# Two-layer block: Toeplitz convolution, quantised gated FFN, cross-attention, top-32 gene gating

A Trainium2 kernel in raw Bass, and a series of changes to it. Each change is traced through the code, then its result is given.

Five engine programs share one block, and each walks a software pipeline over m in which every step is called with its own lag, so that step b belongs to batch b. Sync moves data between DRAM, scratch tensors and SBUF rings; the tensor engine fills PSUM banks such as `X5`, `X6` and `X7`, which the vector and scalar engines read. Gpsimd does elementwise work on SBUF. Counting semaphores order the engines: a step waits for the count of its batch, and reused buffers wait for the count of the batch that last used the slot. Banks are handed round in fixed turns through `x5_free`, `x6_free`, `x7_free` and `o_free`.

## The inputs

The reference program's inputs, by name, type and shape:

~~~text
x: float32 [16, 128, 256]
ctx_2048: float32 [16, 128, 256]
mask_Bx1x2048_fk1: float32 [16, 1, 256]
L0_xattn_ssm_kernel: float32 [16, 256]
L0_xattn_D: float32 [16]
L0_ffn_gate_w: float32 [1024, 256]
L0_ffn_gate_b: float32 [1024]
L0_ffn_val_w: float32 [1024, 256]
L0_ffn_val_b: float32 [1024]
L0_ffn_out_w: float32 [256, 1024]
L0_ffn_out_b: float32 [256]
L1_xattn_Wq: float32 [128, 128]
L1_xattn_bq: float32 [128]
L1_xattn_Wk: float32 [128, 128]
L1_xattn_bk: float32 [128]
L1_xattn_Wv: float32 [128, 128]
L1_xattn_bv: float32 [128]
L1_ffn_Wc: float32 [512, 256]
L1_ffn_temperature: float32 []
L1_ffn_genes: float32 [512, 32]
L1_ffn_Wd: float32 [256, 32]
L1_ffn_Wu: float32 [256, 32]
L1_ffn_norm_w: float32 [256]
L1_ffn_scale: float32 []
~~~

## The kernel

This version passes the check below. Parts that the changes do not touch are left out, as marked.

~~~python
from contextlib import ExitStack
import concourse.bass as bass
from concourse import mybir
F32 = mybir.dt.float32
BF16 = mybir.dt.bfloat16
U32 = mybir.dt.uint32
ALU = mybir.AluOpType
ACT = mybir.ActivationFunctionType
AX = mybir.AxisListType
P = 128
MAGIC = 12582912.0
LN_EPS = 1e-5
RMS_EPS = 1.1920928955078125e-07
NEG = 1000000.0
GONE = -1.0e30
TOPK = 32
PER = 8
GAMMA_AT = 7
def split3(eng, whole, rest, parts):
    eng.tensor_copy(parts[0], whole)
    eng.drain()
    eng.tensor_tensor(rest, whole, parts[0], ALU.subtract)
# ... lines 23 to 26 left out
def build(nc, a, out):
    B, C, L = a["x"].shape
    H, HD = a["ssm"].shape[0], C // a["ssm"].shape[0]
    HID = a["gate_w"].shape[0]
    G, GD = a["genes"].shape
    KL, KH, KG = L // P, HID // P, G // P
    QB, UNITS = B // 4, 4 * H
    NC = 4
    QK_SCALE = 1.0 / float(HD) ** 0.5
    TOEP_AT = (0, 2, 4, 8, 12, 16)
    SEQUENCES = [("x", 0), ("x", 1), ("ctx", 0), ("ctx", 1)] + [(kind, n) for n in range(2, B // 2) for kind in ("x", "ctx")]
    TERM_Q, TERM_K = (0, 0, 0, 1, 1, 2), (0, 1, 2, 0, 1, 0)
    NT = len(TERM_Q)
    GRP, HALF = H // 2, P // 2
    ROWS = HD * NT
    ROW_MASK, ROW_MAX = ROWS, ROWS + NT
    K_MAX, K_ALL = ROWS + NT, ROWS + NT + 3
    assert C == P and L == 2 * P and HD == 8 and K_ALL <= HALF and KG * GD == P
    scr_toep = nc.dram_tensor("scr_toep", [H, P + L], F32, kind="Internal").ap()
    scr_q = nc.dram_tensor("scr_q", [2, P, NT, L], BF16, kind="Internal").ap()
    scr_k = nc.dram_tensor("scr_k", [2, P, NT, L], BF16, kind="Internal").ap()
    scr_mask = nc.dram_tensor("scr_mask", [B, 2, NT, L], BF16, kind="Internal").ap()
    scr_o = nc.dram_tensor("scr_o", [2, H, HD + 1, L], F32, kind="Internal").ap()
    scr_r = nc.dram_tensor("scr_r", [2, H, L], F32, kind="Internal").ap()
    with ExitStack() as ctx:
        def sb(name, shape, dt=F32):
            return ctx.enter_context(nc.sbuf_tensor(name, shape, dt))
        def sem(name):
            return ctx.enter_context(nc.semaphore(name))
        pairs = [ctx.enter_context(nc.psum_tensor(f"pair{i}", [P, 1024], F32)) for i in range(2)]
        banks = [pair[:, 512 * i:512 * (i + 1)] for pair in pairs for i in range(2)]
        banks += [ctx.enter_context(nc.psum_tensor(f"bank{i}", [P, 512], F32)) for i in range(4, 8)]
# ... lines 59 to 131 left out
        KS = [sb(f"KS{k}", [P, GRP, L], BF16) for k in range(3)]
# ... lines 133 to 145 left out
        QS = ring(3, "w_raw", [P, GRP, L], BF16)
# ... lines 147 to 175 left out
        def s(name):
            if name not in made:
                made[name] = ctx.enter_context(nc.semaphore(name))
            return made[name]
        (MEAN1, VAR1, RSTD1, NM1, MEAN2, VAR2, RSTD2, NM2, MEAN3, VAR3, RSTD3, NM3, QX, SX, SG, KAPPA, QH, RH, SH, SO,
         NB, WS, RS, R0) = range(24)
        def col(b, n, m=1):
            return st[:, b % 2, n:n + m]
# ... lines 184 to 188 left out
        def live(b):
            return 0 <= b < B
        block = ctx.enter_context(nc.Block())
        @block.tensor
        def _(pe):
# ... lines 194 to 376 left out
            def maxima(b, g):
                if not live(b):
                    return
                if b == 0 and g == 0:
                    pe.wait_ge(s("w_T_taken"), 8)
                if g == 0:
                    pe.wait_ge(s(f"qs{b % 3}_loaded"), 16 * 8 * (b // 3 + 1))
                if b or g:
                    pe.wait_ge(s("max_free"), GRP * b + g)
                for th in range(KL):
                    for j in range(2):
                        rows, at = tops[j], 2 * L * j + th * L
                        mm = pe.matmul(M[:, at:at + L], QS[b % 3][rows, g, th * P:(th + 1) * P], KS[b % 3][rows, g, :],
                                       start=True, stop=True)
                mm.then_inc(s("max_ready"), 1)
# ... lines 392 to 406 left out
            def values(b, q):
                if not live(b):
                    return
                if q == 0:
                    pe.wait_ge(s("x7_free"), turn7["v", b])
                pe.wait_ge(s("scores_free"), GRP * b + 2 * q + 2)
                take_o("values", b, q)
# ... lines 414 to 443 left out
            def transpose_weights(b):
                if not live(b):
                    return
                pe.wait_ge(s("w_ready"), b + 1)
                take7("weights", b)
                for k in range(KG):
                    mm = pe.transpose(X7[:, k * P:(k + 1) * P], w_top[:, k * P:(k + 1) * P], ident[:])
                mm.then_inc(s("wT_filled"), 1)
            def expressed(b):
                if not live(b):
# ... lines 454 to 456 left out
                    mm = pe.matmul(X7[GD * k:GD * (k + 1), 0:P], genes[:, k, :], wT[:, k, :], start=True, stop=True)
                mm.then_inc(s("expr_filled"), 1)
            def down_up(b):
                if not live(b):
                    return
                take7("down_up", b)
                pe.matmul(X7[:], exprT[:], wduT[:], start=True, stop=True).then_inc(s("down_up_filled"), 1)
            for m in range(18):
                maxima(m - 7, 0)
                transpose_maxima(m - 8)
                gate(m - 2, 0)
                logits_product(m - 10)
                maxima(m - 7, 1)
# ... lines 470 to 549 left out
        def _(sp):
# ... lines 551 to 583 left out
            for n, w in enumerate((a["wq"], a["wk"], a["wv"])):
                sp.dma_start(small_raw[:, n, :], w).then_inc(s("small_in"), 16)
            sp.dma_start(wc_raw[:], a["wc"].rearrange("(k p) d -> p k d", p=P)).then_inc(s("small_in"), 16)
            for n, w in enumerate((a["wd"], a["wu"])):
                for r in range(KG):
                    sp.dma_start(wdu_raw[:, n, :, r, :], w.rearrange("(k p) g -> p k g", p=P)).then_inc(s("small_in"), 16)
            for k in range(KL):
                sp.dma_start(norm_cols[:, k:k + 1], a["norm_w"][k * P:(k + 1) * P].rearrange("(p o) -> p o", o=1)
                              ).then_inc(s("small_in"), 16)
            for n, src in enumerate((a["temperature"], a["scale"])):
                sp.dma_start(temp_scale[:, n:n + 1], bass.AP(src.tensor, 0, [[0, P], [1, 1]])).then_inc(s("small_in"), 16)
            sp.dma_start(out_b[:], bass.AP(a["out_b"].tensor, 0, [[0, P], [1, L]])).then_inc(s("small_in"), 16)
            for n, src in enumerate((a["bq"], a["bk"])):
                sp.dma_start(bqk[:, n:n + 1], src.rearrange("(p o) -> p o", o=1)).then_inc(s("small_in"), 16)
            sp.wait_ge(s("genes_clear"), 1)
            sp.dma_start(bv0[0:1, :], a["bv"].rearrange("(o n) -> o n", o=1)).then_inc(s("genes_in"), 16)
            sp.dma_start(genes[:], a["genes"].rearrange("(k p) c -> p k c", p=P)).then_inc(s("genes_in"), 16)
            sp.wait_ge(s("ones_ready"), 1)
            for k in range(3):
                for j in range(2):
                    sp.dma_start(KS[k][HALF * j + ROW_MAX:HALF * j + ROW_MAX + 3, :, :], one_rows[:]
                                 ).then_inc(s("ks_ones_in"), 16)
            sp.wait_ge(s("mask_parts_ready"), 1)
# ... lines 607 to 613 left out
            def load_bias_terms(m):
                if m != 0:
                    return
                sp.wait_ge(s("clear_sp"), 1)
                sp.wait_ge(s("bias_parts_ready"), 1)
                for r in range(NT):
                    for n in range(2):
                        sp.dma_start(b6[r:r + 1, HID * n:HID * (n + 1)], bias_parts[:, TERM_K[r], n, :]).then_inc(
                            s("b6_loaded"), 16)
            def load_denominator_masks(m):
                if m != 0:
                    return
                for h in range(H):
                    sp.dma_start(mask32_all[8 * h:8 * h + 8, :, :], a["mask"].rearrange("b o (r l) -> (o r) b l", l=32)
                                 ).then_inc(s("mask32_in"), 16)
            def load_x(b):
                if not live(b):
                    return
                if b >= 2:
                    sp.wait_ge(s("x7_free"), turn7["y", b - 2])
                sp.dma_start(x_b[b % 2][:], a["x"][b]).then_inc(s(f"x_b{b % 2}_loaded"), 16)
            def load_context(b):
                if not live(b):
                    return
                k = b % NC
                if 2 <= b < NC:
                    sp.wait_ge(s("w_int_ready"), 3)
                if b >= NC:
                    sp.wait_ge(s("v_bank_ready"), b - NC + 1)
                    sp.wait_ge(s("x6_free"), turn6["qk", b - NC])
                sp.dma_start(ctx_m[k], a["ctx"][b]).then_inc(s(f"ctx{k}_loaded"), 16)
                sp.dma_start(mask_b[k][:], bass.AP(a["mask"].tensor, b * L, [[0, P], [1, L]])).then_inc(
                    s(f"ctx{k}_loaded"), 16)
            def write_qk_parts(b):
                if not live(b):
                    return
                k = b % 2
                sp.wait_ge(s("qk_parts_ready"), b + 1)
                if b >= 2:
                    sp.wait_ge(s(f"qs{(b - 2) % 3}_loaded"), 16 * 8 * ((b - 2) // 3 + 1))
                first = 0
                for run in (3, 2, 1):
                    terms = slice(first, first + run)
                    sp.dma_start(scr_q[k, :, terms, :], qk_parts[k][:, TERM_Q[first], 0:1, :].broadcast_to([P, run, L])
                                 ).then_inc(s(f"parts{k}_written"), 16)
                    sp.dma_start(scr_k[k, :, terms, :], qk_parts[k][:, 0:run, 1, :]).then_inc(s(f"parts{k}_written"), 16)
                    first += run
            def load_stacked_qk(b):
                if not live(b):
                    return
                k, n = b % 2, b % 3
                loaded = s(f"qs{n}_loaded")
                if b >= 3:
                    sp.wait_ge(s("scores_ready"), GRP * (b - 2))
                if b == 0:
                    sp.wait_ge(s("mask_terms_written"), 16 * 6)
                    sp.wait_ge(s("ks_ones_in"), 96)
                at = b * (2 * NT * L)
                for j in range(2):
                    rows = slice(HALF * j + ROW_MASK, HALF * j + ROW_MASK + NT)
                    sp.dma_start(QS[n][rows, :, :], bass.AP(scr_mask.tensor, at, [[L, NT], [0, GRP], [1, L]])
                                 ).then_inc(loaded, 16)
                    sp.dma_start(KS[n][rows, :, :], bass.AP(scr_mask.tensor, at + NT * L, [[L, NT], [0, GRP], [1, L]])
                                 ).then_inc(loaded, 16)
                sp.wait_ge(s(f"parts{k}_written"), 16 * 6 * (b // 2 + 1))
                stacked = "(g j c) t l -> j (c t) g l"
                for j in range(2):
                    rows = slice(HALF * j, HALF * j + ROWS)
                    sp.dma_start(QS[n][rows, :, :], scr_q[k].rearrange(stacked, g=GRP, j=2)[j]).then_inc(loaded, 16)
                    sp.dma_start(KS[n][rows, :, :], scr_k[k].rearrange(stacked, g=GRP, j=2)[j]).then_inc(loaded, 16)
            def load_max_rows(b):
                if not live(b):
                    return
                sp.wait_ge(s("o_free"), turn_o["maxima", b])
                for j in range(2):
                    sp.dma_start(QS[b % 3][HALF * j + ROW_MAX:HALF * j + ROW_MAX + 3, :, :],
                                 nm_rows[3 * GRP * j:3 * GRP * (j + 1), :]).then_inc(s(f"max_rows{b % 2}_loaded"), 16)
            def write_attention(b):
                if not live(b):
                    return
                k = b % 2
                sp.wait_ge(s("o_free"), turn_o["values", b, 3])
                if b >= 2:
                    sp.wait_ge(s(f"o_nat{k}_loaded"), 32 * (b // 2))
                for jj in range(4):
                    sp.dma_start(scr_o[k].rearrange("(q j) d l -> j d q l", j=4)[jj],
                                 o_quad[32 * jj:32 * jj + HD + 1, :, :]).then_inc(s(f"o{k}_written"), 16)
            def load_attention(b):
                if not live(b):
                    return
                k = b % 2
                sp.wait_ge(s(f"o{k}_written"), 64 * (b // 2 + 1))
                if b >= 2:
                    sp.wait_ge(s(f"den{k}_written"), 16 * (b // 2))
                    sp.wait_ge(s("x3_ready"), b - 1)
                at = k * H * (HD + 1) * L + HD * L
                sp.dma_start(den32[k][:], bass.AP(scr_o.tensor, at, [[(HD + 1) * L, H], [32, L // 32], [1, 32]])
                             ).then_inc(s(f"den{k}_loaded"), 16)
                sp.dma_start(o_nat[k], scr_o[k, :, 0:HD, :]).then_inc(s(f"o_nat{k}_loaded"), 16)
            def write_inverses(b):
                if not live(b):
                    return
                k = b % 2
                sp.wait_ge(s("den_ready"), b + 1)
                sp.dma_start(scr_r[k].rearrange("h (r l) -> (h r) l", l=32), den32[k][:]).then_inc(s(f"den{k}_written"), 16)
            def spread_inverses(b):
                if not live(b):
                    return
                k = b % 2
                sp.wait_ge(s(f"den{k}_written"), 16 * (b // 2 + 1))
                sp.dma_start(o_den[k], bass.AP(scr_r.tensor, k * H * L, [[L, H], [0, HD], [1, L]])
                             ).then_inc(s(f"o_nat{k}_loaded"), 16)
            def write_result(b):
                if not live(b):
                    return
                sp.wait_ge(s("res_ready"), b + 1)
                sp.dma_start(out[b], res[b % 2][:]).then_inc(s(f"res{b % 2}_out"), 16)
            for m in range(18):
                write_attention(m - 10)
                load_bias_terms(m - 1)
                load_max_rows(m - 9)
                load_denominator_masks(m - 7)
                load_attention(m - 10)
                write_qk_parts(m - 7)
                write_inverses(m - 10)
                write_result(m - 14)
                spread_inverses(m - 10)
                load_stacked_qk(m - 7)
                load_context(m - 4)
                load_x(m)
            for m in range(18, B + 14):
                write_qk_parts(m - 7)
                write_attention(m - 10)
                load_max_rows(m - 9)
                load_attention(m - 10)
                write_inverses(m - 10)
                write_result(m - 14)
                load_context(m - 4)
                load_x(m)
                spread_inverses(m - 10)
                load_stacked_qk(m - 7)
            for k in range(2):
                sp.wait_ge(s(f"res{k}_out"), 16 * (B // 2))
        @block.gpsimd
        def _(pool):
            pool.memset(ident[:], 0.0)
            pool.memset(ident16[:], 0.0)
            pool.memset(half_neg[:], -0.5)
            pool.memset(neg_magic[:], -MAGIC)
            pool.drain()
            for m in (ident, ident16):
                pool.affine_select(out=m[:], in_=m[:], compare_op=ALU.not_equal, fill=1.0, base=0,
                                   pattern=[[-1, P]], channel_multiplier=1)
            pool.drain().then_inc(s("ident_ready"), 1)
            pool.memset(bv0[:], 0.0)
            pool.drain().then_inc(s("genes_clear"), 1)
            pool.wait_ge(s("toep_row_in"), 32)
            pool.tensor_tensor(toep_row[:, P:P + 1], toep_row[:, P:P + 1], d_col[:], ALU.add).then_inc(
                s("toep_row_ready"), 1)
            pool.memset(ones[:], 1.0)
            pool.memset(one_rows[:], 1.0)
            pool.drain().then_inc(s("ones_ready"), 1)
            for k in range(2):
                pool.memset(s6[k][:], 0.0)
            def rstd_quarter(q):
                batches = slice(QB * q, QB * (q + 1))
                pool.wait_ge(s("var_quarter_ready"), q + 1)
                pool.tensor_scalar(rstd_all[:, batches], mv_all[:, batches, 1], LN_EPS, 1.0, ALU.add, ALU.mult)
                pool.drain()
# ... lines 783 to 827 left out
            def later_products(m, j):
                u = H + PER * m + j
                if m >= 0 and u < UNITS:
                    products(u)
            for u in range(H):
# ... lines 833 to 843 left out
                if u == 13:
                    split_bias()
            def normalise(b, src, dst, mean, out_col, scale, add, done):
                pool.tensor_scalar(col(b, out_col), col(b, mean + 1), scale, add, ALU.mult, ALU.add)
                pool.tensor_scalar(col(b, out_col + 1), col(b, mean), -1.0, 1.0, ALU.mult, ALU.mult)
# ... lines 849 to 859 left out
            def add_output_bias(b):
                if not live(b):
                    return
                pool.wait_ge(s("x7_free"), turn7["y", b])
                if b >= 2:
                    pool.wait_ge(s("x5_free"), turn5["ffn", b - 2])
                pool.tensor_tensor(x1b[b % 2], x1[b % 2], out_b[:], ALU.add).then_inc(s("x1b_ready"), 1)
# ... lines 867 to 871 left out
            def scale_parts(b):
# ... lines 873 to 886 left out
                pool.drain()
                pool.tensor_tensor(s6[k][:, 5:6], col(b, R0), s6[k][:, 3:4], ALU.subtract).then_inc(s("s6_ready"), 1)
            def gate_times_value(b, half):
                if not live(b):
# ... lines 891 to 931 left out
            def add_attention(b):
# ... lines 933 to 937 left out
                pool.drain()
                pool.tensor_tensor(x3[b % 3], x2[:, b % 6, :], o_nat[k], ALU.add).then_inc(s("x3_ready"), 1)
            def normalise_x3(b):
                if not live(b):
                    return
                pool.wait_ge(s("var3_ready"), b + 1)
                normalise(b, x3[b % 3], xr[b % 3], MEAN3, RSTD3, 1.0 + RMS_EPS, RMS_EPS * LN_EPS, "xr_ready")
            def chosen_weights(b):
                if not live(b):
                    return
                pool.wait_ge(s("exs_ready"), b + 1)
                if b >= 1:
                    pool.wait_ge(s("wT_filled"), b)
                pool.tensor_tensor(w_top, e_all, e_left, ALU.subtract).then_inc(s("w_ready"), 1)
            def down_times_xr(b):
                if not live(b):
                    return
                pool.wait_ge(s("down_ready"), b + 1)
                if b >= 1:
                    pool.wait_ge(s("x7_free"), turn7["down_up", b - 1])
                pool.tensor_tensor(dx, down, xr[b % 3], ALU.mult).then_inc(s("dx_ready"), 1)
            def final_sum(b):
                if not live(b):
                    return
                pool.wait_ge(s("x7_free"), turn7["down_up", b])
                if b >= 2:
                    pool.wait_ge(s(f"res{b % 2}_out"), 16 * (b // 2))
                pool.tensor_tensor(res[b % 2][:], dxu, x3[b % 3], ALU.add).then_inc(s("res_ready"), 1)
            for m in range(18):
                final_sum(m - 12)
                later_products(m - 2, 0)
                add_output_bias(m - 2)
                later_products(m - 2, 1)
                scale_parts(m - 1)
                later_products(m - 2, 2)
# ... lines 973 to 1008 left out
        def _(act):
# ... lines 1010 to 1077 left out
            def copy_choice_weights(m):
                if m != 0:
                    return
                act.wait_ge(s("w_T_ready"), 8)
                for dk in range(KL):
                    mm = act.activation(wcT[:, dk, :], banks[dk][:], ACT.Copy, scale=norm_cols[:, dk:dk + 1])
                mm.then_inc(s("w_T_taken"), 1)
# ... lines 1085 to 1097 left out
            def copy_xqT(b):
                if not live(b):
                    return
                act.wait_ge(s("xqT_filled"), b + 1)
                act.activation(xqT.rearrange("p k t -> p (k t)"), X5[:, 0:L], ACT.Copy, bias=-MAGIC)
                act.activation(s6T, bank16[5][:, 2 * L:2 * L + P], ACT.Copy).then_inc(s("x5_free"), 1)
            def tanh_gate(b, half):
                if not live(b):
                    return
                act.wait_ge(s("gate_ready"), 2 * b + half + 1)
                act.activation(tanh_g, X5[:], ACT.Tanh, scale=col(b, SG)).then_inc(s("tanh_ready"), 1)
            def copy_value(b, half):
                if not live(b):
                    return
                act.wait_ge(s("value_ready"), 2 * b + half + 1)
                if b >= 1:
                    act.wait_ge(s("hid_ready"), 2 * b + half - 1)
                act.activation(val[half], X6[:], ACT.Copy).then_inc(s("x6_free"), 1)
            def quantise_hidden(b):
                if not live(b):
                    return
                act.wait_ge(s("sh_ready"), b + 1)
                for half in range(2):
                    cols = slice(512 * half, 512 * (half + 1))
                    act.activation(hid[:, cols], hid[:, cols], ACT.Copy, scale=col(b, SH), bias=MAGIC
                                   ).then_inc(s("hq_ready"), 1)
            def copy_hidden_T(b, half):
                if not live(b):
                    return
                bank, free = ((X5, "x5_free"), (X6, "x6_free"))[half]
                act.wait_ge(s("hidT_filled"), 2 * b + half + 1)
                act.activation(hqT[:, 4 * half:4 * half + 4, :].rearrange("p k t -> p (k t)"), bank[:], ACT.Copy,
                               bias=-MAGIC).then_inc(s(free), 1)
            def value_operand(b):
                if not live(b):
                    return
# ... lines 1134 to 1136 left out
                act.activation(v_aug[b % 2][:, :, :, 0:HD], X7[:, 0:L].rearrange("p (k h d) -> p k h d", h=H, d=HD), ACT.Copy
                               ).then_inc(s("x7_free"), 1)
            def copy_max_rows(b):
                if not live(b):
                    return
# ... lines 1142 to 1144 left out
                act.activation(nm_rows, bank16[4][0:6 * GRP, 0:L], ACT.Copy).then_inc(s("o_free"), 1)
            def exps(b, g):
                if not live(b):
                    return
                done = 4 * b + g // 2 - 1
                act.wait_ge(s("scores_ready"), GRP * b + g + 1)
                if g % 2 == 0 and done >= 1:
                    act.wait_ge(s("o_ready"), done)
                act.activation(probs[g % 4].rearrange("p j l -> p (j l)"), SC[:], ACT.Exp).then_inc(s("scores_free"), 1)
            def collect(b, q):
                if not live(b):
                    return
                act.wait_ge(s("o_ready"), 4 * b + q + 1)
                if q == 0 and b >= 1:
                    act.wait_ge(s(f"o{(b - 1) % 2}_written"), 64 * ((b - 1) // 2 + 1))
                act.activation(o_quad[:, q, :], O[:, 0:L], ACT.Copy).then_inc(s("o_free"), 1)
            def copy_xrT(b):
                if not live(b):
                    return
                act.wait_ge(s("xrT_filled"), b + 1)
                act.activation(xrT.rearrange("p k t -> p (k t)"), X7[:, 0:L], ACT.Copy).then_inc(s("x7_free"), 1)
            def copy_logits(b):
                if not live(b):
                    return
                act.wait_ge(s("logits_filled"), b + 1)
                if b >= 2:
                    act.wait_ge(s("best_struck"), 4 * (b - 2) + 1)
                act.activation(logits[b % 2], X7[:], ACT.Copy).then_inc(s("x7_free"), 1)
            def exp_logits(b):
                if not live(b):
                    return
                act.wait_ge(s("nb_ready"), b + 1)
                if b >= 1:
                    act.wait_ge(s("w_ready"), b)
                act.activation(e_all, logits[b % 2], ACT.Exp, bias=col(b, NB), scale=temp_scale[:, 0:1])
            def exp_left(b):
                if not live(b):
                    return
                act.wait_ge(s("best_struck"), 4 * (b + 1))
                act.activation(e_left, left, ACT.Exp, bias=col(b, NB), scale=temp_scale[:, 0:1])
                act.activation(best_e[:], best[:], ACT.Exp, bias=col(b, NB), scale=temp_scale[:, 0:1],
                               accum_out=col(b, WS)).then_inc(s("exs_ready"), 1)
            def copy_wT(b):
                if not live(b):
                    return
                act.wait_ge(s("wT_filled"), b + 1)
                act.activation(wT.rearrange("p k t -> p (k t)"), X7[:], ACT.Copy).then_inc(s("x7_free"), 1)
            def copy_exprT(b):
                if not live(b):
                    return
                act.wait_ge(s("expr_filled"), b + 1)
                act.activation(exprT[:], X7[:, 0:P], ACT.Copy).then_inc(s("x7_free"), 1)
            def tanh_down(b):
                if not live(b):
                    return
                act.wait_ge(s("down_up_filled"), b + 1)
                act.wait_ge(s("rs_ready"), b + 1)
                if b >= 1:
                    act.wait_ge(s("dx_ready"), b)
                act.activation(down, X7[:, 0:L], ACT.Tanh, scale=col(b, RS)).then_inc(s("down_ready"), 1)
            for m in range(18):
                copy_xqT(m - 3)
                exps(m - 10, 3)
                collect(m - 10, 0)
                copy_projection_weights(m - 4)
                exps(m - 10, 4)
                copy_exprT(m - 13)
# ... lines 1212 to 1231 left out
                copy_value(m - 3, 1)
                copy_out_weights(m)
                exps(m - 9, 1)
                copy_wT(m - 12)
                copy_choice_weights(m - 4)
                exps(m - 9, 2)
            for m in range(18, B + 13):
                exps(m - 10, 3)
                collect(m - 10, 0)
                exps(m - 10, 4)
                copy_exprT(m - 13)
                collect(m - 10, 1)
                copy_xqT(m - 3)
                exps(m - 10, 5)
                tanh_down(m - 13)
                exps(m - 10, 6)
                quantise_hidden(m - 4)
                exps(m - 10, 7)
                collect(m - 10, 2)
                exp_logits(m - 12)
                copy_xrT(m - 11)
                collect(m - 10, 3)
                copy_hidden_T(m - 4, 0)
                copy_hidden_T(m - 4, 1)
                value_operand(m - 8)
                copy_max_rows(m - 9)
                tanh_gate(m - 3, 0)
                exp_left(m - 12)
                copy_logits(m - 11)
                tanh_gate(m - 3, 1)
                copy_value(m - 3, 0)
                exps(m - 9, 0)
                copy_value(m - 3, 1)
                exps(m - 9, 1)
                exps(m - 9, 2)
                copy_wT(m - 12)
        @block.vector
        def _(dve):
            def moments(q):
                dve.wait_ge(s(f"x_quarter{q}_in"), 16)
                for b in range(QB * q, QB * (q + 1)):
                    dve.bn_stats(stat6_all[:, b, :], x_all[:, b, :])
                dve.drain()
                for b in range(QB * q, QB * (q + 1)):
                    dve.bn_aggr(mv_all[:, b, :], stat6_all[:, b, :])
                dve.drain().then_inc(s("var_quarter_ready"), 1)
# ... lines 1278 to 1315 left out
            def later_query(m, j):
                u = H + PER * m + j
                if m >= 0 and u < UNITS:
                    apply_query(u)
            def later_sum(m, j):
                u = H + PER * m + j
                if m >= 0 and u < UNITS:
                    sum_terms(u)
# ... lines 1324 to 1332 left out
                    dve.tensor_scalar(gammas[:], X5[:, 0:3], 1.0 / (HID * L), 1e-5, ALU.mult, ALU.max)
                    dve.drain()
                    dve.reciprocal(inv_gammas[:], gammas[:])
                    dve.drain().then_inc(s("gammas_ready"), 1)
                if 3 <= u < 2 + len(SEQUENCES) - 4 and u % 2:
                    copy_sequence("ctx", (u + 1) // 2)
            dve.wait_ge(s("small_in"), 16 * 19)
            for k in range(KL):
                up = wdu_raw[:, 1, k].rearrange("p r g -> p (r g)")
                dve.tensor_scalar(up, up, norm_cols[:, k:k + 1], temp_scale[:, 1:2],
                                  ALU.mult, ALU.mult)
            dve.tensor_scalar(temp_scale[:, 0:1], temp_scale[:, 0:1], 0.1, None, ALU.max)
            dve.tensor_scalar(bqk[:, 0:1], bqk[:, 0:1], QK_SCALE, None, ALU.mult)
            dve.drain()
            dve.reciprocal(temp_scale[:, 0:1], temp_scale[:, 0:1])
            dve.drain().then_inc(s("small_ready"), 1)
# ... lines 1349 to 1352 left out
            def moments_of(b, n, mean, done):
                dve.wait_ge(s(f"st6_{n}_ready"), b + 1)
                dve.bn_aggr(col(b, mean, 2), st6[:, n, :]).then_inc(s(done), 1)
            def first_sum(b):
                if not live(b):
                    return
                dve.wait_ge(s("y_T_ready"), b + 1)
                dve.wait_ge(s(f"x_b{b % 2}_loaded"), 16 * (b // 2 + 1))
                if b >= 2:
                    dve.wait_ge(s("xn1_ready"), b - 1)
                    dve.wait_ge(s("x1b_ready"), b - 1)
                dve.tensor_tensor(x1[b % 2], X7[:, 0:L], x_b[b % 2][:], ALU.add).then_inc(s("x7_free"), 1)
            def gather_x1(b):
                if not live(b):
                    return
                dve.wait_ge(s("x7_free"), turn7["y", b])
                gather(b, 0, x1[b % 2], "var1_ready")
            def moments_x1(b):
                if not live(b):
                    return
                moments_of(b, 0, MEAN1, "var1_ready")
            def largest_x(b):
                if not live(b):
                    return
# ... lines 1377 to 1380 left out
                dve.tensor_reduce(col(b, QX), xq[b % 2], AX.X, ALU.max, apply_absolute_value=True
                                  ).then_inc(s("largest_x_ready"), 1)
            def quantum_x(b):
                if not live(b):
                    return
                dve.wait_ge(s("largest_x_ready"), b + 1)
                dve.tensor_scalar(col(b, QX), col(b, QX), 1e-5, 1.0 / 127.0, ALU.max, ALU.mult).then_inc(s("qx_ready"), 1)
            def scale_x(b):
                if not live(b):
                    return
                dve.wait_ge(s("qx_ready"), b + 1)
                dve.reciprocal(col(b, SX), col(b, QX)).then_inc(s("sx_ready"), 1)
            def open_gate(b, half):
                if not live(b):
                    return
                dve.wait_ge(s("tanh_ready"), 2 * b + half + 1)
                if half == 0 and b >= 1:
                    dve.wait_ge(s("hidT_filled"), 2 * b)
                dve.scalar_tensor_tensor(hid[:, 512 * half:512 * (half + 1)], tanh_g, 1.0, X5[:], ALU.add, ALU.mult
                                         ).then_inc(s("x5_free"), 1)
            def largest_hidden(b):
                if not live(b):
                    return
# ... lines 1404 to 1406 left out
                dve.tensor_reduce(col(b, QH), hid, AX.X, ALU.max, apply_absolute_value=True
                                  ).then_inc(s("largest_hidden_ready"), 1)
            def quantum_hidden(b):
                if not live(b):
                    return
                dve.wait_ge(s("largest_hidden_ready"), b + 1)
                dve.tensor_scalar(col(b, QH), col(b, QH), col(b, KAPPA), 1e-5, ALU.mult, ALU.max).then_inc(s("qh_ready"), 1)
            def inverse_hidden(b):
                if not live(b):
                    return
                dve.wait_ge(s("qh_ready"), b + 1)
                dve.reciprocal(col(b, RH), col(b, QH)).then_inc(s("rh_ready"), 1)
            def scale_hidden(b):
                if not live(b):
                    return
                dve.wait_ge(s("rh_ready"), b + 1)
                dve.tensor_scalar(col(b, SH), col(b, RH), col(b, KAPPA), 127.0, ALU.mult, ALU.mult).then_inc(s("sh_ready"), 1)
# ... lines 1424 to 1444 left out
            def bias_and_mask_qk(b):
                if not live(b):
                    return
                k = b % NC
                dve.wait_ge(s("qk_bank_ready"), b + 1)
                if b >= 1:
                    dve.wait_ge(s("qk_parts_ready"), b)
                dve.scalar_tensor_tensor(qk[:, 1, :], mask_b[k][:], bqk[:, 1:2], X6[:, L:2 * L], ALU.mult, ALU.add)
                dve.scalar_tensor_tensor(qk[:, 0, :], X6[:, 0:L], bqk[:, 0:1], mask_b[k][:], ALU.add, ALU.mult
                                         ).then_inc(s("x6_free"), 1)
            def maxima(b, g):
                if not live(b):
                    return
                if g == 0 and b >= 1:
                    dve.wait_ge(s("nm_parts_ready"), b)
                dve.wait_ge(s("max_ready"), GRP * b + g + 1)
                dve.tensor_reduce(neg_max[:, :, 2 * g:2 * g + 2].rearrange("p t j -> p j t"),
                                  M[:].rearrange("p (j t s) -> p j t s", t=KL, s=L), AX.X, ALU.max, negate=True
                                  ).then_inc(s("max_free"), 1)
            def inverse_denominators(b):
                if not live(b):
                    return
                k = b % 2
                dve.wait_ge(s(f"den{k}_loaded"), 16 * (b // 2 + 1))
                dve.reciprocal(den32[k][:], den32[k][:]).then_inc(s("den_inverted"), 1)
            def mask_denominators(b):
                if not live(b):
                    return
                k = b % 2
                if b == 0:
                    dve.wait_ge(s("mask32_in"), 16 * H)
                dve.wait_ge(s("den_inverted"), b + 1)
                dve.tensor_tensor(den32[k][:], den32[k][:], mask32_all[:, b, :], ALU.mult).then_inc(s("den_ready"), 1)
            def gather_x3(b):
                if not live(b):
                    return
                dve.wait_ge(s("x3_ready"), b + 1)
                gather(b, 2, x3[b % 3], "var3_ready")
            def moments_x3(b):
                if not live(b):
                    return
                if b >= 2:
                    dve.wait_ge(s("xr_ready"), b - 1)
                moments_of(b, 2, MEAN3, "var3_ready")
            def top_first(b):
                if not live(b):
                    return
                dve.wait_ge(s("x7_free"), turn7["logits", b])
                if b >= 1:
                    dve.wait_ge(s("exs_ready"), b)
                dve.max(best[:, 0:8], logits[b % 2]).then_inc(s("best_found"), 1)
            def top_bias(b):
                if not live(b):
                    return
                dve.wait_ge(s("best_found"), 4 * b + 1)
                dve.tensor_scalar(col(b, NB), best[:, 0:1], temp_scale[:, 0:1], -1.0, ALU.mult, ALU.mult).then_inc(
                    s("nb_ready"), 1)
            def top_strike(b, r):
                if not live(b):
                    return
                dve.wait_ge(s("best_found"), 4 * b + r + 1)
                dve.match_replace(left, best[:, 8 * r:8 * r + 8], logits[b % 2] if r == 0 else left, GONE
                                  ).then_inc(s("best_struck"), 1)
            def top_next(b, r):
                if not live(b):
                    return
                dve.wait_ge(s("best_struck"), 4 * b + r)
                dve.max(best[:, 8 * r:8 * r + 8], left).then_inc(s("best_found"), 1)
            def inverse_weight_sum(b):
                if not live(b):
                    return
                dve.wait_ge(s("exs_ready"), b + 1)
                dve.reciprocal(col(b, RS), col(b, WS)).then_inc(s("rs_ready"), 1)
            def down_times_up(b):
                if not live(b):
                    return
                dve.wait_ge(s("dx_ready"), b + 1)
                if b >= 1:
                    dve.wait_ge(s("res_ready"), b)
                dve.scalar_tensor_tensor(dxu, X7[:, L:2 * L], col(b, RS), dx, ALU.mult, ALU.mult).then_inc(
                    s("x7_free"), 1)
            for m in range(18):
                later_sum(m - 3, 2)
                later_query(m - 3, 3)
                bias_and_mask_qk(m - 6)
                later_sum(m - 3, 3)
                maxima(m - 8, 3)
                later_query(m - 3, 4)
# ... lines 1533 to 1575 left out
                open_gate(m - 2, 1)
                moments_x1(m)
                inverse_denominators(m - 9)
                maxima(m - 7, 2)
                mask_denominators(m - 9)
                later_query(m - 2, 2)
            for m in range(18, B + 12):
                bias_and_mask_qk(m - 6)
                maxima(m - 8, 3)
                inverse_weight_sum(m - 12)
                largest_hidden(m - 3)
                maxima(m - 8, 4)
                top_next(m - 11, 1)
                quantum_hidden(m - 3)
                top_strike(m - 11, 1)
                inverse_hidden(m - 3)
                maxima(m - 8, 5)
                top_next(m - 11, 2)
                gather_x3(m - 10)
                scale_hidden(m - 3)
                top_bias(m - 11)
                moments_x3(m - 10)
                maxima(m - 8, 6)
                second_sum(m - 4)
                down_times_up(m - 12)
                maxima(m - 8, 7)
                gather_x2(m - 4)
                moments_x2(m - 4)
                largest_x(m - 1)
                top_strike(m - 11, 2)
                top_next(m - 11, 3)
                quantum_x(m - 1)
                top_strike(m - 11, 3)
                scale_x(m - 1)
                maxima(m - 7, 0)
                open_gate(m - 2, 0)
                maxima(m - 7, 1)
                first_sum(m)
                open_gate(m - 2, 1)
                top_first(m - 10)
                inverse_denominators(m - 9)
                gather_x1(m)
                maxima(m - 7, 2)
                mask_denominators(m - 9)
                top_strike(m - 10, 0)
                moments_x1(m)
_IN = dict(x="x", ctx_2048="ctx", mask_Bx1x2048_fk1="mask", L0_xattn_ssm_kernel="ssm", L0_xattn_D="d",
           L0_ffn_gate_w="gate_w", L0_ffn_gate_b="gate_b", L0_ffn_val_w="val_w", L0_ffn_val_b="val_b",
           L0_ffn_out_w="out_w", L0_ffn_out_b="out_b", L1_xattn_Wq="wq", L1_xattn_bq="bq", L1_xattn_Wk="wk",
           L1_xattn_bk="bk", L1_xattn_Wv="wv", L1_xattn_bv="bv", L1_ffn_Wc="wc", L1_ffn_temperature="temperature",
           L1_ffn_genes="genes", L1_ffn_Wd="wd", L1_ffn_Wu="wu", L1_ffn_norm_w="norm_w", L1_ffn_scale="scale")
def kernel(**inputs):
    import numpy as np
# ... lines 1629 to 1632 left out
    for name, short in _IN.items():
# ... lines 1634 to 1639 left out
        aps[short] = nc.dram_tensor("in_" + short, v.shape, mybir.dt.from_np(v.dtype), kind="ExternalInput").ap()
    shape = inputs["x"].shape
    out = nc.dram_tensor("out_x", shape, F32, kind="ExternalOutput").ap()
# ... lines 1643 to 1646 left out
~~~

## The check

Each version is built for the chip and then run in the instruction-level simulator with its race detector on. The run must end, and the outputs must be finite and agree with the reference within bounds. A version can fail by a data race (a PSUM bank conflict among them), a semaphore race, a deadlock, NaN or inf, wrong values, a read of memory that it has not written, or a refusal by the build. The simulator fills memory that was never written with NaN and refuses most reads of bytes that still belong to an earlier tile.

## Change 1, to the kernel above

~~~diff
--- before.py
+++ after.py
@@ -765,6 +765,7 @@
                 pool.affine_select(out=m[:], in_=m[:], compare_op=ALU.not_equal, fill=1.0, base=0,
                                    pattern=[[-1, P]], channel_multiplier=1)
             pool.drain().then_inc(s("ident_ready"), 1)
+            pool.memset(genes[:], 0.0)
             pool.memset(bv0[:], 0.0)
             pool.drain().then_inc(s("genes_clear"), 1)
             pool.wait_ge(s("toep_row_in"), 32)
@@ -773,6 +774,7 @@
             pool.memset(ones[:], 1.0)
             pool.memset(one_rows[:], 1.0)
             pool.drain().then_inc(s("ones_ready"), 1)
+            pool.memset(wduT[:], 0.0)
             for k in range(2):
                 pool.memset(s6[k][:], 0.0)
             def rstd_quarter(q):
@@ -963,7 +965,7 @@
                 if b >= 2:
                     pool.wait_ge(s(f"res{b % 2}_out"), 16 * (b // 2))
                 pool.tensor_tensor(res[b % 2][:], dxu, x3[b % 3], ALU.add).then_inc(s("res_ready"), 1)
-            for m in range(18):
+            for m in range(B + 12):
                 final_sum(m - 12)
                 later_products(m - 2, 0)
                 add_output_bias(m - 2)
~~~

On gpsimd the change adds zero memsets of `genes` and `wduT` and lengthens the loop from `range(18)` to `range(B + 12)`. Two things are to be checked: whether the memset of `wduT` is ordered by a semaphore against the instructions that fill and read `wduT`, and whether each gpsimd step for m from 18 on is issued exactly once over the whole block.

`genes` is zeroed ahead of the drain that raises `genes_clear`, and sync waits for `genes_clear` before it loads `genes`. The memset of `wduT` carries no increment; the next drain printed after it is in `rstd_quarter`. The lines that fill `wduT` are not printed, and the second place decides without them.

`final_sum` raises `res_ready`, and `write_result(b)` waits for `b + 1` for every live batch. With `range(18)` the printed loop ends at `final_sum(5)`. The kernel therefore issues `final_sum(6)` onward after that loop, since `final_sum(6)` waits for 16 * 3 = 48 on `res0_out`, the results of batches 0, 2 and 4. The diff removes none of it, while `range(B + 12)` already reaches `final_sum(B - 1)`.

So `final_sum(6)` is issued a second time, with its `x7_free` turn and its 48 long past. `write_result(B - 2)` may still be reading `res[0]`; its completion takes `res0_out` to 16 * (B // 2), and the largest count `final_sum` awaits there is 16 less. The repeated write of `res[0]` races with that read.

Verdict: it fails with a data race.

Result: the version failed with a data race.

~~~text
RaceCondition: Single-core race (core 0)
WRITE(res0) without proper synchronization with prior op READ(res0) that updates res0_out to 128, but this WRITE only waited on res0_out >= 112. The prior op is SDMA packets on HWDGE queue of SP (qSPDynamicHW) engines 0,1,2,3,4,5,6,7,8,9,10,11,12,13,14,15 (#529 on engine 0).
Prior Instruction I-4624 :  SP DMACopy wait:S[res_ready]>=15 out=[dt.float32@out_x_set+458752:[[256, 128], [1, 256]]] in=[dt.float32@res0_set:[[256, 128], [1, 256]]] queue=qSPDynamicHW mode=Copy oob_is_err=True cce_op=AluOpType.bypass single_packet=False ant_dge_precooked=True  update:S[res0_out]+=16
[cut]
~~~

## Change 2, to the kernel above

~~~diff
--- before.py
+++ after.py
@@ -31,6 +31,7 @@
     G, GD = a["genes"].shape
     KL, KH, KG = L // P, HID // P, G // P
     QB, UNITS = B // 4, 4 * H
+    LAST = 1
     NC = 4
     QK_SCALE = 1.0 / float(HD) ** 0.5
     TOEP_AT = (0, 2, 4, 8, 12, 16)
@@ -597,7 +598,7 @@
                 sp.dma_start(bqk[:, n:n + 1], src.rearrange("(p o) -> p o", o=1)).then_inc(s("small_in"), 16)
             sp.wait_ge(s("genes_clear"), 1)
             sp.dma_start(bv0[0:1, :], a["bv"].rearrange("(o n) -> o n", o=1)).then_inc(s("genes_in"), 16)
-            sp.dma_start(genes[:], a["genes"].rearrange("(k p) c -> p k c", p=P)).then_inc(s("genes_in"), 16)
+            sp.dma_start(genes[:, :, 0:GD], a["genes"].rearrange("(k p) c -> p k c", p=P)).then_inc(s("genes_in"), 16)
             sp.wait_ge(s("ones_ready"), 1)
             for k in range(3):
                 for j in range(2):
@@ -728,7 +729,7 @@
                     return
                 sp.wait_ge(s("res_ready"), b + 1)
                 sp.dma_start(out[b], res[b % 2][:]).then_inc(s(f"res{b % 2}_out"), 16)
-            for m in range(18):
+            for m in range(B + 14):
                 write_attention(m - 10)
                 load_bias_terms(m - 1)
                 load_max_rows(m - 9)
@@ -741,17 +742,6 @@
                 load_stacked_qk(m - 7)
                 load_context(m - 4)
                 load_x(m)
-            for m in range(18, B + 14):
-                write_qk_parts(m - 7)
-                write_attention(m - 10)
-                load_max_rows(m - 9)
-                load_attention(m - 10)
-                write_inverses(m - 10)
-                write_result(m - 14)
-                load_context(m - 4)
-                load_x(m)
-                spread_inverses(m - 10)
-                load_stacked_qk(m - 7)
             for k in range(2):
                 sp.wait_ge(s(f"res{k}_out"), 16 * (B // 2))
         @block.gpsimd
@@ -943,21 +933,21 @@
                 pool.wait_ge(s("var3_ready"), b + 1)
                 normalise(b, x3[b % 3], xr[b % 3], MEAN3, RSTD3, 1.0 + RMS_EPS, RMS_EPS * LN_EPS, "xr_ready")
             def chosen_weights(b):
-                if not live(b):
-                    return
-                pool.wait_ge(s("exs_ready"), b + 1)
+                if not 0 <= b < B - LAST:
+                    return
+                pool.wait_ge(s("left_ready"), b + 1)
                 if b >= 1:
                     pool.wait_ge(s("wT_filled"), b)
                 pool.tensor_tensor(w_top, e_all, e_left, ALU.subtract).then_inc(s("w_ready"), 1)
             def down_times_xr(b):
-                if not live(b):
+                if not 0 <= b < B - LAST:
                     return
                 pool.wait_ge(s("down_ready"), b + 1)
                 if b >= 1:
                     pool.wait_ge(s("x7_free"), turn7["down_up", b - 1])
                 pool.tensor_tensor(dx, down, xr[b % 3], ALU.mult).then_inc(s("dx_ready"), 1)
             def final_sum(b):
-                if not live(b):
+                if not 0 <= b < B - LAST:
                     return
                 pool.wait_ge(s("x7_free"), turn7["down_up", b])
                 if b >= 2:
@@ -1181,7 +1171,7 @@
                 if not live(b):
                     return
                 act.wait_ge(s("best_struck"), 4 * (b + 1))
-                act.activation(e_left, left, ACT.Exp, bias=col(b, NB), scale=temp_scale[:, 0:1])
+                act.activation(e_left, left, ACT.Exp, bias=col(b, NB), scale=temp_scale[:, 0:1]).then_inc(s("left_ready"), 1)
                 act.activation(best_e[:], best[:], ACT.Exp, bias=col(b, NB), scale=temp_scale[:, 0:1],
                                accum_out=col(b, WS)).then_inc(s("exs_ready"), 1)
             def copy_wT(b):
@@ -1235,7 +1225,7 @@
                 copy_wT(m - 12)
                 copy_choice_weights(m - 4)
                 exps(m - 9, 2)
-            for m in range(18, B + 13):
+            for m in range(18, B + 11):
                 exps(m - 10, 3)
                 collect(m - 10, 0)
                 exps(m - 10, 4)
@@ -1265,6 +1255,13 @@
                 exps(m - 9, 1)
                 exps(m - 9, 2)
                 copy_wT(m - 12)
+            copy_exprT(B - 2)
+            exp_logits(B - 1)
+            tanh_down(B - 2)
+            exp_left(B - 1)
+            copy_wT(B - 1)
+            copy_exprT(B - 1)
+            tanh_down(B - 1)
         @block.vector
         def _(dve):
             def moments(q):
@@ -1515,6 +1512,17 @@
                     return
                 dve.wait_ge(s("exs_ready"), b + 1)
                 dve.reciprocal(col(b, RS), col(b, WS)).then_inc(s("rs_ready"), 1)
+            def last_chosen_weights(b):
+                dve.wait_ge(s("left_ready"), b + 1)
+                dve.wait_ge(s("wT_filled"), b)
+                dve.tensor_tensor(w_top, e_all, e_left, ALU.subtract).then_inc(s("w_ready"), 1)
+            def last_down_times_xr(b):
+                dve.wait_ge(s("down_ready"), b + 1)
+                dve.tensor_tensor(dx, down, xr[b % 3], ALU.mult).then_inc(s("dx_ready"), 1)
+            def last_sum(b):
+                dve.wait_ge(s("x7_free"), turn7["down_up", b])
+                dve.wait_ge(s(f"res{b % 2}_out"), 16 * (b // 2))
+                dve.tensor_tensor(res[b % 2][:], dxu, x3[b % 3], ALU.add).then_inc(s("res_ready"), 1)
             def down_times_up(b):
                 if not live(b):
                     return
@@ -1579,7 +1587,7 @@
                 maxima(m - 7, 2)
                 mask_denominators(m - 9)
                 later_query(m - 2, 2)
-            for m in range(18, B + 12):
+            for m in range(18, B + 10):
                 bias_and_mask_qk(m - 6)
                 maxima(m - 8, 3)
                 inverse_weight_sum(m - 12)
@@ -1619,6 +1627,21 @@
                 mask_denominators(m - 9)
                 top_strike(m - 10, 0)
                 moments_x1(m)
+            inverse_weight_sum(B - 2)
+            top_next(B - 1, 1)
+            top_strike(B - 1, 1)
+            top_bias(B - 1)
+            for r in (2, 3):
+                top_next(B - 1, r)
+                if r == 2:
+                    top_strike(B - 1, 2)
+            top_strike(B - 1, 3)
+            down_times_up(B - 2)
+            last_chosen_weights(B - 1)
+            inverse_weight_sum(B - 1)
+            last_down_times_xr(B - 1)
+            down_times_up(B - 1)
+            last_sum(B - 1)
 _IN = dict(x="x", ctx_2048="ctx", mask_Bx1x2048_fk1="mask", L0_xattn_ssm_kernel="ssm", L0_xattn_D="d",
            L0_ffn_gate_w="gate_w", L0_ffn_gate_b="gate_b", L0_ffn_val_w="val_w", L0_ffn_val_b="val_b",
            L0_ffn_out_w="out_w", L0_ffn_out_b="out_b", L1_xattn_Wq="wq", L1_xattn_bq="bq", L1_xattn_Wk="wk",
~~~

The change merges the two sync loops, slices the `genes` load, adds `left_ready`, and moves the last batch's final gpsimd steps to vector. Two things are to be checked: whether every wait in the merged sync order can be met without a DMA queued behind it, and whether vector's writes and increments of `w_ready`, `dx_ready` and `res_ready` for batch `B - 1` follow gpsimd's earlier ones.

From m = 18 the merged order differs from the removed loop by two swaps. `write_qk_parts(m - 7)` now follows `write_attention(m - 10)`, `load_max_rows(m - 9)` and `load_attention(m - 10)`. Its parts go to `load_stacked_qk(m - 7)`, which stood behind those three in both orders. `spread_inverses(m - 10)` and `load_stacked_qk(m - 7)` now precede `load_context(m - 4)` and `load_x(m)`. They await `write_inverses(m - 10)` and `write_qk_parts(m - 7)`, both issued earlier, and 8 * (m - 9) scores, which `exps(m - 10, 7)` awaits ahead of the `collect(m - 10, 3)` that `write_attention(m - 10)` awaits. Every wait looks back.

Gpsimd raises `w_ready`, `dx_ready` and `res_ready` B - 1 times each. `last_chosen_weights(B - 1)` waits for `wT_filled` at B - 1, raised by `transpose_weights(B - 2)` after `w_ready` reached B - 1. `down_times_up(B - 2)` awaits `dx_ready` at B - 1 and reads `dx` before `last_down_times_xr(B - 1)` overwrites it. `down_times_up(B - 1)` awaits `res_ready` at B - 1, and `last_sum(B - 1)` awaits the DMA of result B - 3. Vector's increments are the B-th. `left_ready` is raised one activation before `exs_ready`, by the write of `e_left` itself, and `chosen_weights` does not read the `best_e` and `WS` written after it. The calls after the shortened scalar and vector loops are the steps that those loops no longer reach.

Verdict: it passes the check.

Result: the version passed the check.

## Change 3, on top of change 2

This one passes the check and is taken as given; some later changes start from it.

~~~diff
--- before.py
+++ after.py
@@ -598,7 +598,7 @@
                 sp.dma_start(bqk[:, n:n + 1], src.rearrange("(p o) -> p o", o=1)).then_inc(s("small_in"), 16)
             sp.wait_ge(s("genes_clear"), 1)
             sp.dma_start(bv0[0:1, :], a["bv"].rearrange("(o n) -> o n", o=1)).then_inc(s("genes_in"), 16)
-            sp.dma_start(genes[:, :, 0:GD], a["genes"].rearrange("(k p) c -> p k c", p=P)).then_inc(s("genes_in"), 16)
+            sp.dma_start(genes[:], a["genes"].rearrange("(k p) c -> p k c", p=P)).then_inc(s("genes_in"), 16)
             sp.wait_ge(s("ones_ready"), 1)
             for k in range(3):
                 for j in range(2):
@@ -729,7 +729,7 @@
                     return
                 sp.wait_ge(s("res_ready"), b + 1)
                 sp.dma_start(out[b], res[b % 2][:]).then_inc(s(f"res{b % 2}_out"), 16)
-            for m in range(B + 14):
+            for m in range(18):
                 write_attention(m - 10)
                 load_bias_terms(m - 1)
                 load_max_rows(m - 9)
@@ -742,6 +742,17 @@
                 load_stacked_qk(m - 7)
                 load_context(m - 4)
                 load_x(m)
+            for m in range(18, B + 14):
+                write_qk_parts(m - 7)
+                write_attention(m - 10)
+                load_max_rows(m - 9)
+                load_attention(m - 10)
+                write_inverses(m - 10)
+                write_result(m - 14)
+                load_context(m - 4)
+                load_x(m)
+                spread_inverses(m - 10)
+                load_stacked_qk(m - 7)
             for k in range(2):
                 sp.wait_ge(s(f"res{k}_out"), 16 * (B // 2))
         @block.gpsimd
~~~

## Change 4, on top of change 3

~~~diff
--- before.py
+++ after.py
@@ -461,7 +461,8 @@
                 if not live(b):
                     return
                 take7("down_up", b)
-                pe.matmul(X7[:], exprT[:], wduT[:], start=True, stop=True).then_inc(s("down_up_filled"), 1)
+                pe.matmul(X7[:, 0:L], exprT[:], wduT[:, 0:L], start=True, stop=True).then_inc(s("down_filled"), 1)
+                pe.matmul(X7[:, L:2 * L], exprT[:], wduT[:, L:2 * L], start=True, stop=True).then_inc(s("up_filled"), 1)
             for m in range(18):
                 maxima(m - 7, 0)
                 transpose_maxima(m - 8)
@@ -1198,7 +1199,7 @@
             def tanh_down(b):
                 if not live(b):
                     return
-                act.wait_ge(s("down_up_filled"), b + 1)
+                act.wait_ge(s("down_filled"), b + 1)
                 act.wait_ge(s("rs_ready"), b + 1)
                 if b >= 1:
                     act.wait_ge(s("dx_ready"), b)
@@ -1537,6 +1538,7 @@
             def down_times_up(b):
                 if not live(b):
                     return
+                dve.wait_ge(s("up_filled"), b + 1)
                 dve.wait_ge(s("dx_ready"), b + 1)
                 if b >= 1:
                     dve.wait_ge(s("res_ready"), b)
~~~

The change splits the `down_up` matmul into two halves of `X7`, with `down_filled` awaited by `tanh_down` and `up_filled` by `down_times_up`. Two things are to be checked: whether `tanh_down` may read `X7[:, 0:L]` when only `down_filled` has been signalled, given the second matmul into that bank, and whether both halves are complete and read before `x7_free` passes `X7` on.

`X7[:]` is 2 * L = 512 fp32 columns, 2 KiB, so `X7[:, 0:L]` and `X7[:, L:2 * L]` are halves of one PSUM bank. The tensor engine issues the matmul that raises `down_filled` and then the one that raises `up_filled`; both write all 128 partitions. `tanh_down` waits for `down_filled` at b + 1, for `rs_ready` from vector's `inverse_weight_sum(b)` and for `dx_ready` at b from the batch before. None of these counts follows the second matmul. The scalar engine may therefore read the lower half while the tensor engine writes the upper half. The Trainium skill, on its page "PSUM — Partial Sum Buffer", says that two engines on one bank and quadrant at the same time collide even at disjoint columns, and that the hardware does not arbitrate.

`down_times_up` raises `x7_free` after `up_filled` at b + 1 and `dx_ready` at b + 1. The latter follows `down_ready`, hence the read in `tanh_down`. The handover of `X7` is ordered; the read inside the turn is not, and it conflicts with the second matmul.

Verdict: it fails with a data race.

Result: the version failed with a data race.

~~~text
PsumBankConflict: PSUM bank conflict (core 0): Activation READ(bank7) and the earlier PE WRITE(bank7) both use PSUM bank 7, partitions 0-31, and nothing orders them: the earlier instruction is PE instruction #1077 and engine Activation is only synchronized with PE instructions through #1076. Two engines may not access one 2048-byte PSUM bank within the same 32-partition quadrant at the same time, reads included and whether or not their bytes overlap (here partitions 0-127 on PE and 0-127 on Activation): the bank is one single-ported RAM per partition and the hardware does not arbitrate. On trn2 the NEFF runs to completion and NRT reports TRAINIUM_NC_ERROR_TYPE_PSUM_COLLISION (NRT_EXEC_COMPLETED_WITH_ERR, code 1004), a colliding read can return corrupted data and a colliding Activation or DVE write is mostly dropped; measured for every pairing of a PE write, an Activation read or write and a DVE read or write in one block, clean across quadrants and across banks. Order the two with a semaphore wait, or put them on different banks. (neuron-cc's scheduler fences such pairs, in a pass concourse does not run; Tile serializes the accesses to each PSUM bank.)
[cut]
~~~

## Change 5, on top of change 3

~~~diff
--- before.py
+++ after.py
@@ -951,20 +951,20 @@
                     pool.wait_ge(s("wT_filled"), b)
                 pool.tensor_tensor(w_top, e_all, e_left, ALU.subtract).then_inc(s("w_ready"), 1)
             def down_times_xr(b):
-                if not 0 <= b < B - LAST:
+                if not live(b):
                     return
                 pool.wait_ge(s("down_ready"), b + 1)
                 if b >= 1:
                     pool.wait_ge(s("x7_free"), turn7["down_up", b - 1])
                 pool.tensor_tensor(dx, down, xr[b % 3], ALU.mult).then_inc(s("dx_ready"), 1)
             def final_sum(b):
-                if not 0 <= b < B - LAST:
+                if not live(b):
                     return
                 pool.wait_ge(s("x7_free"), turn7["down_up", b])
                 if b >= 2:
                     pool.wait_ge(s(f"res{b % 2}_out"), 16 * (b // 2))
                 pool.tensor_tensor(res[b % 2][:], dxu, x3[b % 3], ALU.add).then_inc(s("res_ready"), 1)
-            for m in range(18):
+            for m in range(B + 12):
                 final_sum(m - 12)
                 later_products(m - 2, 0)
                 add_output_bias(m - 2)
~~~

The change lets gpsimd's `down_times_xr` and `final_sum` run for every live batch and lengthens its loop to `range(B + 12)`. Two things are to be checked: whether `dx` and `res` for batch `B - 1` are each written, and `dx_ready` and `res_ready` raised, by one engine only, and whether each gpsimd step from m = 18 on is issued exactly once.

In the version it starts from, `0 <= b < B - LAST` with `LAST = 1` ends gpsimd's two steps at batch B - 2, and vector calls `last_down_times_xr(B - 1)` and `last_sum(B - 1)`. The diff keeps both calls. With `live(b)`, gpsimd's `down_times_xr(B - 1)` writes `dx` too, after `down_ready` at B and the `x7_free` turn of batch B - 2. `down_ready` reaches B through `tanh_down(B - 1)`, which awaits `rs_ready` from `inverse_weight_sum(B - 1)`. Vector's next multiply is the one in `last_down_times_xr(B - 1)`, and nothing gpsimd awaits lies behind it. One count releases both engines, and they write `dx` unordered. `dx_ready` can reach B while the other write is pending.

`write_result` awaits `res_ready` for every batch, and `range(18)` ends at `final_sum(5)`, so gpsimd's block already holds the steps from batch 6 on behind this loop. `range(B + 12)` issues them a second time. Those repeats start after the lengthened loop, which must issue `down_times_xr(B - 1)` ahead of `final_sum(B - 1)`, so the clash on `dx` is met first.

Verdict: it fails with a data race.

Result: the version failed with a data race.

~~~text
RaceCondition: Single-core race (core 0)
WRITE(toep) without proper synchronization with prior op WRITE(toep) which is DVE instruction #822, but this WRITE is only synchronized with DVE instructions through #821.
Prior Instruction I-9601 : DVE TensorTensor wait:S[down_ready]>=16 out=[dt.float32@toep_set+3584:[[4096, 128], [1, 256]]] in=[dt.float32@qT_set+3840:[[4096, 128], [1, 256]], dt.float32@qT_set+2816:[[4096, 128], [1, 256]]] op=AluOpType.mult  update:S[dx_ready]++1
Current Instruction I-6116 :  PL TensorTensor wait:S[x7_free]>=109 out=[dt.float32@toep_set+3584:[[4096, 128], [1, 256]]] in=[dt.float32@qT_set+3840:[[4096, 128], [1, 256]], dt.float32@qT_set+2816:[[4096, 128], [1, 256]]] op=AluOpType.mult  update:S[dx_ready]++1
~~~

## Change 6, to the kernel above

~~~diff
--- before.py
+++ after.py
@@ -1336,10 +1336,9 @@
                     dve.drain().then_inc(s("gammas_ready"), 1)
                 if 3 <= u < 2 + len(SEQUENCES) - 4 and u % 2:
                     copy_sequence("ctx", (u + 1) // 2)
-            dve.wait_ge(s("small_in"), 16 * 19)
+            dve.wait_ge(s("small_in"), 16 * 13)
             for k in range(KL):
-                up = wdu_raw[:, 1, k].rearrange("p r g -> p (r g)")
-                dve.tensor_scalar(up, up, norm_cols[:, k:k + 1], temp_scale[:, 1:2],
+                dve.tensor_scalar(wdu_raw[:, 1, k, :], wdu_raw[:, 1, k, :], norm_cols[:, k:k + 1], temp_scale[:, 1:2],
                                   ALU.mult, ALU.mult)
             dve.tensor_scalar(temp_scale[:, 0:1], temp_scale[:, 0:1], 0.1, None, ALU.max)
             dve.tensor_scalar(bqk[:, 0:1], bqk[:, 0:1], QK_SCALE, None, ALU.mult)
@@ -1523,7 +1522,7 @@
                     dve.wait_ge(s("res_ready"), b)
                 dve.scalar_tensor_tensor(dxu, X7[:, L:2 * L], col(b, RS), dx, ALU.mult, ALU.mult).then_inc(
                     s("x7_free"), 1)
-            for m in range(18):
+            for m in range(B + 12):
                 later_sum(m - 3, 2)
                 later_query(m - 3, 3)
                 bias_and_mask_qk(m - 6)
@@ -1579,46 +1578,6 @@
                 maxima(m - 7, 2)
                 mask_denominators(m - 9)
                 later_query(m - 2, 2)
-            for m in range(18, B + 12):
-                bias_and_mask_qk(m - 6)
-                maxima(m - 8, 3)
-                inverse_weight_sum(m - 12)
-                largest_hidden(m - 3)
-                maxima(m - 8, 4)
-                top_next(m - 11, 1)
-                quantum_hidden(m - 3)
-                top_strike(m - 11, 1)
-                inverse_hidden(m - 3)
-                maxima(m - 8, 5)
-                top_next(m - 11, 2)
-                gather_x3(m - 10)
-                scale_hidden(m - 3)
-                top_bias(m - 11)
-                moments_x3(m - 10)
-                maxima(m - 8, 6)
-                second_sum(m - 4)
-                down_times_up(m - 12)
-                maxima(m - 8, 7)
-                gather_x2(m - 4)
-                moments_x2(m - 4)
-                largest_x(m - 1)
-                top_strike(m - 11, 2)
-                top_next(m - 11, 3)
-                quantum_x(m - 1)
-                top_strike(m - 11, 3)
-                scale_x(m - 1)
-                maxima(m - 7, 0)
-                open_gate(m - 2, 0)
-                maxima(m - 7, 1)
-                first_sum(m)
-                open_gate(m - 2, 1)
-                top_first(m - 10)
-                inverse_denominators(m - 9)
-                gather_x1(m)
-                maxima(m - 7, 2)
-                mask_denominators(m - 9)
-                top_strike(m - 10, 0)
-                moments_x1(m)
 _IN = dict(x="x", ctx_2048="ctx", mask_Bx1x2048_fk1="mask", L0_xattn_ssm_kernel="ssm", L0_xattn_D="d",
            L0_ffn_gate_w="gate_w", L0_ffn_gate_b="gate_b", L0_ffn_val_w="val_w", L0_ffn_val_b="val_b",
            L0_ffn_out_w="out_w", L0_ffn_out_b="out_b", L1_xattn_Wq="wq", L1_xattn_bq="bq", L1_xattn_Wk="wk",
~~~

The change lowers vector's `small_in` wait from 19 to 13 transfers, indexes `wdu_raw` directly, and runs vector's first loop for every m up to `B + 12`. Two things are to be checked: whether `small_in` at `16 * 13` guarantees that `wdu_raw`, `norm_cols`, `temp_scale` and `bqk` have landed, and whether the first loop's order meets the other engines' waits from m = 18.

Sync raises `small_in` by 16 for three loads of `small_raw`, one of `wc_raw`, 2 * KG of `wdu_raw`, two of `norm_cols`, two of `temp_scale`, one of `out_b` and two of `bqk`. KG is 4, since `copy_wT` takes all 512 columns of `X7` as KG blocks of 128. That makes 19 transfers and a final count of 304; the new wait asks for 208. In issue order the thirteenth is `norm_cols[:, 0:1]`, so `norm_cols[:, 1:2]`, `temp_scale` and `bqk` lie behind it. The Trainium skill's page "DMA: Bandwidth & Descriptors" adds that completion is not FIFO per issuing engine and that an intermediate count does not tell which bytes landed. The last thirteen transfers give 208 just as the first thirteen do. The wait names no definite set, and the multiplies after it read `wdu_raw`, `norm_cols`, `temp_scale` and `bqk`.

The direct index `wdu_raw[:, 1, k, :]` covers the same elements as the merged view. The loop order does not decide: vector meets this wait ahead of its first `for m`, and the semaphore race is already there.

Verdict: it fails with a semaphore race.

Result: the version failed with a semaphore race.

~~~text
SemaphoreRace: DVE (I-7560) waits for semaphore $178 small_in >= 208, which can be met by SP (I-3874) (incremented it to 16), SP (I-3875) (incremented it to 32), SP (I-3876) (incremented it to 48), SP (I-3877) (incremented it to 64), SP (I-3878) (incremented it to 80), SP (I-3879) (incremented it to 96), SP (I-3880) (incremented it to 112), SP (I-3881) (incremented it to 128), SP (I-3882) (incremented it to 144), SP (I-3883) (incremented it to 160), SP (I-3884) (incremented it to 176), SP (I-3885) (incremented it to 192), SP (I-3886) (incremented it to 208) and also by SP (I-3880) (incremented it to 112), SP (I-3881) (incremented it to 128), SP (I-3882) (incremented it to 144), SP (I-3883) (incremented it to 160), SP (I-3884) (incremented it to 176), SP (I-3885) (incremented it to 192), SP (I-3886) (incremented it to 208), SP (I-3887) (incremented it to 224), SP (I-3888) (incremented it to 240), SP (I-3889) (incremented it to 256), SP (I-3890) (incremented it to 272), SP (I-3891) (incremented it to 288), SP (I-3892) (incremented it to 304): on hardware the wait may pass after either.
~~~

## Change 7, to the kernel above

~~~diff
--- before.py
+++ after.py
@@ -728,7 +728,7 @@
                     return
                 sp.wait_ge(s("res_ready"), b + 1)
                 sp.dma_start(out[b], res[b % 2][:]).then_inc(s(f"res{b % 2}_out"), 16)
-            for m in range(18):
+            for m in range(B + 14):
                 write_attention(m - 10)
                 load_bias_terms(m - 1)
                 load_max_rows(m - 9)
@@ -741,17 +741,6 @@
                 load_stacked_qk(m - 7)
                 load_context(m - 4)
                 load_x(m)
-            for m in range(18, B + 14):
-                write_qk_parts(m - 7)
-                write_attention(m - 10)
-                load_max_rows(m - 9)
-                load_attention(m - 10)
-                write_inverses(m - 10)
-                write_result(m - 14)
-                load_context(m - 4)
-                load_x(m)
-                spread_inverses(m - 10)
-                load_stacked_qk(m - 7)
             for k in range(2):
                 sp.wait_ge(s(f"res{k}_out"), 16 * (B // 2))
         @block.gpsimd
~~~

The change removes the second sync loop and runs the first loop's order for every m up to `B + 14`. Two things are to be checked: whether the waits in `spread_inverses` and `load_stacked_qk` can be met before `load_context(m - 4)` and `load_x(m)` are issued, and whether those in `load_max_rows(m - 9)` and `load_attention(m - 10)` can be met before `write_qk_parts(m - 7)` is issued.

`spread_inverses(m - 10)` waits for `den{k}_written`, raised by `write_inverses(m - 10)` two lines above it. The wait of that step, `den_ready` at m - 9, stood ahead of both loads in the removed loop too; vector's `mask_denominators(m - 10)` runs in iteration m - 1, before `first_sum(m)` asks for `load_x(m)`. `load_stacked_qk(m - 7)` waits for `GRP * (b - 2)`, that is 8 * (m - 9) scores. `exps(m - 10, 7)` awaits exactly this count and precedes `collect(m - 10, 3)`, which `write_attention(m - 10)` has awaited. Its `parts{k}_written` comes from `write_qk_parts(m - 7)`, issued above. Neither load is needed.

`write_qk_parts(m - 7)` fills `scr_q` and `scr_k` for `load_stacked_qk(m - 7)`, which stood behind `load_max_rows(m - 9)` and `load_attention(m - 10)` in the removed loop as well. `load_max_rows(m - 9)` awaits `copy_max_rows(m - 9)`, whose maxima read the operands stacked two iterations back. `load_attention(m - 10)` awaits `write_attention(m - 10)` at the head of the iteration, `write_inverses(m - 12)` and `x3` of batch m - 12. All of these lie earlier in the order.

Verdict: it passes the check.

Result: the version passed the check.
